# A change to a kernel

A Trainium2 kernel in Tile for eight cores. Each change is traced through the code before it is run; then its result is given, and at the end why.

## The inputs

From the reference program:

~~~python
kernel_name = 'mk_decoder_postln_d1_seqx_r4_3a990d'
~~~

The reference program's inputs, by name, type and shape, before any split over the cores:

~~~text
x: bfloat16 [4, 512, 512]
fside_BxS2xS2_0: bfloat16 [4, 512, 512]
ctx_1024: bfloat16 [4, 512, 256]
L0_attn_Wq: bfloat16 [2048, 512]
L0_attn_Wk: bfloat16 [512, 512]
L0_attn_Wv: bfloat16 [512, 512]
L0_attn_Wo: bfloat16 [512, 2048]
L0_ffn_up_weight: bfloat16 [2048, 512]
L0_ffn_down_weight: bfloat16 [512, 2048]
L0_ffn_up_scale: bfloat16 [2048]
L0_ffn_down_scale: bfloat16 [512]
L0_ffn_output_scale: bfloat16 [1]
~~~

## The kernel

This version passes the check below.

~~~python
import numpy as np
import ml_dtypes
from concourse import bass, mybir
from concourse.kernels.custom_comms.operand import DstId, remote_transfer
from concourse.libnrt import PhysicalAddress, get_dma_mask_from_physical, logical_to_physical_core_id
F32 = mybir.dt.float32
BF = mybir.dt.bfloat16
U16 = mybir.dt.uint16
I32 = mybir.dt.int32
ACT = mybir.ActivationFunctionType
ALU = mybir.AluOpType
X = mybir.AxisListType.X
ET = mybir.EngineType
B, L, D = 4, 512, 512
HD = 64
NKV = 4
NC = 8
ALPHA = 0.015
CSHIFT = 12.0
COUNT = 128 * 64
LN_EPS = 1e-5
EPS = 1e-6
MAGIC = 12582912.0
GROUPS = [list(range(8))]
EARLY = {"xT", "wkT", "wvT", "wqT0", "wqT1", "tab", "mask", "wt", "kT", "kD", "qT", "fT",
         "osb", "vaug", "neg1", "madd", "oT", "woT"}
LATE = {"sS", "wsa", "xsa", "gmsg", "cmsg", "ab", "hT", "gq", "gqT", "x2", "x2b", "x2T", "fin", "cq", "cqT", "cbc", "gbc", "a_", "aq", "aqT", "xq", "xqT2"}
def input_shard_spec():
    return {
        "x": (("core_a", "core_b"), None, None),
        "fside_BxS2xS2_0": (("core_a", "core_b"), None, None),
        "ctx_1024": (("core_a", "core_b"), None, None),
        "L0_attn_Wq": ("hbm", None),
        "L0_attn_Wk": ("hbm", None),
        "L0_attn_Wv": ("hbm", None),
        "L0_attn_Wo": (None, "hbm"),
    }
def _tables():
    inv = 1.0 / 10000.0 ** (np.arange(0, HD, 2, dtype=np.float64) / HD)
    pos = np.arange(L, dtype=np.float64)
    ang = pos[None, :] * np.repeat(inv, 2)[:, None]
    cos, sin = np.cos(ang), np.sin(ang)
    cos = np.concatenate([cos, cos], 0)
    sin = np.concatenate([sin, sin], 0)
    wt = 8.0 * ALPHA * np.sqrt(np.log(pos + 1.0) / np.log(float(L)))
    wt = np.broadcast_to(wt[None, :], (128, L))
    tab = np.stack([cos, sin, wt], 1).reshape(128, 3 * L)
    k = np.arange(128)
    mask = np.where(k[:, None] <= k[None, :], 0xFFFF, 0).astype(np.uint16)
    qpos = 128 * np.arange(4)[None, :, None] + k[:, None, None]
    madd = np.where(np.arange(L)[None, None, :] <= qpos, 0.0, -3.0e38)
    rot = np.zeros((128, 128), np.float32)
    for e in range(0, 128, 2):
        rot[e + 1, e] = -1.0
        rot[e, e + 1] = 1.0
    bf = ml_dtypes.bfloat16
    one = np.concatenate([tab[:, 0:2 * L], rot], 1).astype(bf)
    return one, tab[:, 2 * L:].astype(bf), mask, madd.astype(bf)
def kernel(tc, ins, outs):
    nc = tc.nc
    x_d = ins["x"]
    out_d = outs[0]
    tab_np, wt_np, mask_np, madd_np = _tables()
    tab_d = nc.inline_tensor(tab_np, name="c_tab")
    mask_d = nc.inline_tensor(mask_np, name="c_mask")
    madd_d = nc.inline_tensor(madd_np, name="c_madd")
    wt_d = nc.inline_tensor(wt_np, name="c_wt")
    idb_d = nc.inline_tensor(np.eye(128).astype(ml_dtypes.bfloat16), name="c_idb")
    idf_d = nc.inline_tensor(np.eye(128).astype(np.float32), name="c_idf")
    pid = nc.partition_id()
    par = pid % 2
    opp = (pid + 1) % 2
    from contextlib import ExitStack
    with ExitStack() as es:
        sb = es.enter_context(tc.tile_pool(name="sb", bufs=1))
        wk = es.enter_context(tc.tile_pool(name="wk", bufs=2))
        early = ExitStack()
        ps = early.enter_context(tc.psum_pool(name="ps", bufs=1))
        at = early.enter_context(tc.tile_pool(name="at", bufs=1))
        late = {}
        def T(shape, dt, name):
            if name in EARLY or name.startswith("pt"):
                return at.tile(shape, dt, name=name)
            if name in LATE:
                return late["pool"].tile(shape, dt, name=name)
            return sb.tile(shape, dt, name=name)
        xT = T([128, 4, L], BF, "xT")
        wkT = T([128, 4, 256], BF, "wkT")
        wvT = T([128, 4, 256], BF, "wvT")
        wqT = [T([128, 4, 512], BF, f"wqT{p}") for p in range(2)]
        woT = T([128, 8, 512], BF, "woT")
        upT = T([128, 4, 2048], BF, "upT")
        dnT = T([128, 16, 512], BF, "dnT")
        tabs = T([128, 2 * L + 128], BF, "tab")
        tab = tabs[:, 0:2 * L].rearrange("p (a q) -> p a q", a=2)
        rot = tabs[:, 2 * L:2 * L + 128]
        wt = T([128, L], BF, "wt")
        mask = T([128, 128], U16, "mask")
        idb = T([128, 128], BF, "idb")
        idf = T([128, 128], F32, "idf")
        xn = T([128, 2, D], BF, "xn")
        gn = T([128, 4, D], BF, "gn")
        cn = T([128, 4, 256], BF, "cn")
        ups = T([16, 128], BF, "ups")
        dns = T([1, 513], BF, "dns")
        with tc.manual_schedule(engines={ET.SP}):
            nc.sync.dma_start_transpose(out=xT[:], in_=x_d[0])
            nc.sync.dma_start_transpose(out=wkT[:], in_=ins["L0_attn_Wk"][:, :])
            nc.sync.dma_start_transpose(out=wqT[0][:, :, 0:128], in_=ins["L0_attn_Wq"][0:128, :])
            nc.sync.dma_start(out=tabs[:], in_=tab_d[:, :])
            nc.sync.dma_start(out=wt[:], in_=wt_d[:, :])
            nc.sync.dma_start_transpose(out=wvT[:], in_=ins["L0_attn_Wv"][:, :])
            nc.sync.dma_start_transpose(out=wqT[0][:, :, 128:512], in_=ins["L0_attn_Wq"][128:512, :])
            nc.sync.dma_start(out=mask[:], in_=mask_d[:, :])
            nc.sync.dma_start_transpose(out=wqT[1][:], in_=ins["L0_attn_Wq"][512:1024, :])
            nc.sync.dma_start(out=idb[:], in_=idb_d[:, :])
            for a in range(2):
                nc.sync.dma_start_transpose(out=woT[:, 4 * a:4 * a + 4, :], in_=ins["L0_attn_Wo"][:, a * 512:(a + 1) * 512])
            g_v = ins["fside_BxS2xS2_0"][0].rearrange("(u a p) d -> a p u d", u=2, a=2)
            c_v = ins["ctx_1024"][0].rearrange("(z a p) (h f) -> z h p a f", z=2, a=2, h=2)
            for i, w in enumerate((par, opp)):
                nc.sync.dma_start(out=gn[:, 2 * i:2 * i + 2, :], in_=g_v[bass.ds(w, 1)].rearrange("o p u d -> (o p) u d"))
            for i, w in enumerate((par, opp)):
                for k, v in enumerate((par, opp)):
                    nc.sync.dma_start(out=cn[:, 2 * i:2 * i + 2, 128 * k:128 * k + 128],
                                      in_=c_v[bass.ds(w, 1), bass.ds(v, 1)].rearrange("o q p a f -> (o q p) a f"))
            nc.sync.dma_start(out=ups[:], in_=ins["L0_ffn_up_scale"].rearrange("(a p) -> a p", p=128))
            nc.sync.dma_start(out=dns[:, 0:512], in_=ins["L0_ffn_down_scale"].rearrange("(o d) -> o d", o=1))
            nc.sync.dma_start(out=dns[:, 512:513], in_=ins["L0_ffn_output_scale"].rearrange("(o d) -> o d", o=1))
            for a in range(4):
                nc.sync.dma_start_transpose(out=upT[:, :, a * 512:(a + 1) * 512], in_=ins["L0_ffn_up_weight"][a * 512:(a + 1) * 512, :])
            for a in range(4):
                nc.sync.dma_start_transpose(out=dnT[:, 4 * a:4 * a + 4, :], in_=ins["L0_ffn_down_weight"][:, a * 512:(a + 1) * 512])
            nc.sync.dma_start(
                out=xn[:], in_=x_d[0].rearrange("(c t p) d -> c p t d", c=2, t=2)[bass.ds(par, 1)].rearrange("o p t d -> (o p) t d"))
            nc.sync.dma_start(out=idf[:], in_=idf_d[:, :])
        neg1 = T([128, 128], BF, "neg1")
        wrm = T([128, 512], BF, "wrm")
        ones1 = T([1, 128], BF, "ones1")
        cbias = T([128, 1], F32, "cbias")
        mhalf = T([128, 1], F32, "mhalf")
        half = T([128, 1], F32, "half")
        vaug = T([128, 4, NKV, 65], BF, "vaug")
        NPT = 3
        pts = [T([128, 4, 2, 512], BF, f"pt{i}") for i in range(NPT)]
        kD = T([128, NKV, L], BF, "kD")
        qT = T([128, NC, L], BF, "qT")
        fT = T([128, NC, L], BF, "fT")
        osb = T([128, 4, 1024], BF, "osb")
        oT = T([128, NC, 512], BF, "oT")
        rec = T([128, NC, 4, 2], F32, "rec")
        x1 = T([128, 2, D], F32, "x1")
        x1b = T([128, 2, D], BF, "x1b")
        upf = T([128, 16], F32, "upf")
        obs = T([128, 1], F32, "obs")
        dbc = T([128, 512], F32, "dbc")
        rgc = T([128, 4], F32, "rgc")
        rcc = T([128, 2], F32, "rcc")
        good = T([128, 64], F32, "good")
        cnt = T([128, 1], F32, "cnt")
        onesf = T([128, 1], F32, "onesf")
        flag = T([1, 1], I32, "flag")
        magp = T([128, 1], F32, "magp")
        magn = T([128, 1], F32, "magn")
        psnd = T([128, 2, D], F32, "psnd")
        prcv = [T([128, D], F32, f"prcv{t}") for t in range(2)]
        recv1 = T([128, 4], F32, "recv1")
        recv2 = T([128, 2], F32, "recv2")
        grcv = T([128, 1028], U16, "grcv")
        crcv = T([128, 516], U16, "crcv")
        every = [T([128, 8, D], BF, f"every{t}") for t in range(2)]
        st = {}
        def warm(n, wm):
            for _ in range(n):
                nc.tensor.matmul(wm, lhsT=wrm[:, 0:128], rhs=wrm[:], start=True, stop=True)
        def k_mm(p):
            acc = ps.tile([128, 512], F32, name="acc", tag="acc", bufs=2)
            for b in range(4):
                nc.tensor.matmul(acc[:], lhsT=wkT[:, b, p * 128:(p + 1) * 128], rhs=xT[:, b, :], start=b == 0, stop=b == 3)
            raw = wk.tile([128, 512], BF, name="raw", tag="kraw", bufs=2)
            nc.scalar.copy(raw[:], acc[:])
            t1 = wk.tile([128, 512], BF, name="t1", tag="kt1", bufs=2)
            nc.gpsimd.tensor_tensor(out=t1[:], in0=raw[:], in1=tab[:, 0, :], op=ALU.mult)
            st["k", p] = raw, t1
        def k_rot(p):
            raw, t1 = st["k", p]
            rps = ps.tile([128, 512], F32, name="rps", tag="acc", bufs=2)
            nc.tensor.matmul(rps[:], lhsT=rot, rhs=raw[:], start=True, stop=True)
            t2 = wk.tile([128, 512], BF, name="t2", tag="t2", bufs=2)
            nc.vector.tensor_tensor(out=t2[:], in0=rps[:], in1=tab[:, 1, :], op=ALU.mult)
            st["kt2", p] = t2
        def k_add(p, i):
            t1, t2 = st["k", p][1], st["kt2", p]
            r, o_ = slice(64 * i, 64 * i + 64), slice(64 * (1 - i), 64 * (1 - i) + 64)
            nc.vector.tensor_tensor(out=kD[r, 2 * p + i, :], in0=t1[r, :], in1=t2[r, :], op=ALU.add)
            (nc.vector if p == 0 and i == 0 else nc.gpsimd).tensor_copy(kD[o_, 2 * p + i, :], kD[r, 2 * p + i, :])
        def v_mm(t):
            acc = ps.tile([128, 256], F32, name="acc", tag="acc", bufs=2)
            for b in range(4):
                nc.tensor.matmul(acc[:], lhsT=xT[:, b, t * 128:(t + 1) * 128], rhs=wvT[:, b, :], start=b == 0, stop=b == 3)
            (nc.scalar.copy if t < 2 else nc.vector.tensor_copy)(vaug[:, t, :, 0:64], acc[:].rearrange("p (h e) -> p h e", h=NKV))
        def q_mm(c):
            acc = ps.tile([128, 512], F32, name="acc", tag="acc", bufs=2)
            m0 = (c % 4) * 128
            for b in range(4):
                nc.tensor.matmul(acc[:], lhsT=wqT[c // 4][:, b, m0:m0 + 128], rhs=xT[:, b, :], start=b == 0, stop=b == 3)
            st["qacc", c] = acc
        def q_raw(c):
            raw = wk.tile([128, 512], BF, name="raw", tag="raw", bufs=3)
            nc.scalar.copy(raw[:], st["qacc", c][:])
            st["raw", c] = raw
        def q_sq(c):
            sq = wk.tile([128, 512], BF, name="sq", tag="sq", bufs=2)
            nc.scalar.activation(sq[:], st["qacc", c][:], ACT.Square)
            st["sq", c] = sq
        def q_t1(c, eng):
            t1 = wk.tile([128, 512], BF, name="t1", tag="t1", bufs=2)
            eng.tensor_tensor(out=t1[:], in0=st["raw", c][:], in1=tab[:, 0, :], op=ALU.mult)
            st["t1", c] = t1
        def q_sqr(c, eng):
            sq = wk.tile([128, 512], BF, name="sq", tag="sq", bufs=2)
            eng.tensor_tensor(out=sq[:], in0=st["raw", c][:], in1=st["raw", c][:], op=ALU.mult)
            st["sq", c] = sq
        def q_rot(c):
            rps = ps.tile([128, 512], F32, name="rps", tag="acc", bufs=2)
            nc.tensor.matmul(rps[:], lhsT=rot, rhs=st["raw", c][:], start=True, stop=True)
            st["rps", c] = rps
        def q_t2(c):
            t2 = wk.tile([128, 512], BF, name="t2", tag="t2", bufs=2)
            nc.vector.tensor_tensor(out=t2[:], in0=st["rps", c][:], in1=tab[:, 1, :], op=ALU.mult)
            st["t2", c] = t2
        def q_add(c):
            nc.vector.tensor_tensor(out=qT[:, c, :], in0=st["t1", c][:], in1=st["t2", c][:], op=ALU.add)
        def q_f(c, eng):
            eng.tensor_tensor(out=fT[:, c, :], in0=st["sq", c][:], in1=wt[:], op=ALU.mult)
        def scores(c, jks):
            sc = ps.tile([128, 2, 512], F32, name="sc", tag="sc", bufs=2)
            off = 0
            for jk in jks:
                q0 = 128 * jk
                n = L - q0
                o_ = [sc[:, h, off:off + n] for h in range(2)]
                for h in range(2):
                    r = slice(64 * h, 64 * h + 64)
                    nc.tensor.matmul(o_[h], lhsT=neg1[r, :], rhs=fT[r, c, q0:], start=True, stop=False)
                for h in range(2):
                    r = slice(64 * h, 64 * h + 64)
                    nc.tensor.matmul(o_[h], lhsT=kD[r, c // 2, jk * 128:(jk + 1) * 128], rhs=qT[r, c, q0:], start=False, stop=True)
                st["sc", c, jk] = sc[:, :, off:off + n]
                off += n
        def exps(c, jk):
            nc.scalar.activation(pts[c % NPT][:, jk, :, 128 * jk:], st["sc", c, jk], ACT.Exp, bias=cbias[:], scale=0.125)
        def masks(c, jk):
            dv = pts[c % NPT][:, jk, :, 128 * jk:128 * jk + 128].bitcast(U16)
            (nc.vector if jk < 2 or c == NC - 1 else nc.gpsimd).tensor_tensor(out=dv, in0=dv, in1=mask[:].unsqueeze(1).to_broadcast([128, 2, 128]), op=ALU.bitwise_and)
        def pv(c, i):
            pt = pts[c % NPT]
            o = ps.tile([128, 2, 2, 65], F32, name="o", tag="o", bufs=2)
            for tt in range(2):
                t = 2 * i + tt
                for h in range(2):
                    for jk in range(t + 1):
                        nc.tensor.matmul(o[:, tt, h, :], lhsT=pt[:, jk, h, t * 128:(t + 1) * 128], rhs=vaug[:, jk, c // 2, :],
                                         start=jk == 0, stop=jk == t)
            st["o", c, i] = o
        def norm(c, i):
            o = st["o", c, i]
            rc = rec[:, c, 2 * i:2 * i + 2, :]
            nc.vector.reciprocal(rc, o[:, :, :, 64])
            nc.vector.tensor_tensor(out=osb[:, 2 * i:2 * i + 2, c * 128:(c + 1) * 128].rearrange("p t (h e) -> p t h e", h=2),
                                    in0=o[:, :, :, 0:64], in1=rc.unsqueeze(3).to_broadcast([128, 2, 2, 64]), op=ALU.mult)
        def otr(cs, tag="acc"):
            n = len(cs)
            tp = ps.tile([128, n, 512], BF, name="tp", tag=tag, bufs=2)
            for i, c in enumerate(cs):
                for t in range(4):
                    nc.tensor.transpose(tp[:, i, t * 128:(t + 1) * 128], osb[:, t, c * 128:(c + 1) * 128], idb[:])
            st["tp", cs[0]] = tp
        def otc(cs):
            n = len(cs)
            tp = st["tp", cs[0]]
            nc.vector.tensor_copy(oT[:, cs[0]:cs[0] + n, bass.ds(opp * 256, 256)], tp[:, :, 0:256])
            nc.vector.tensor_copy(oT[:, cs[0]:cs[0] + n, bass.ds(par * 256, 256)], tp[:, :, 256:512])
        def ln_a(y):
            st_ = wk.tile([128, 6], F32, name="st", tag="st", bufs=2)
            nc.vector.bn_stats(st_[:], y)
            return ln_rs(st_[:])
        def ln_rs(st_):
            mv = wk.tile([128, 2], F32, name="mv", tag="mv", bufs=2)
            nc.vector.bn_aggr(mv[:], st_)
            rs = wk.tile([128, 1], F32, name="rs", tag="rs", bufs=2)
            nc.vector.tensor_scalar(out=rs[:], in0=mv[:, 1:2], scalar1=LN_EPS, scalar2=None, op0=ALU.add)
            nc.gpsimd.tensor_tensor(out=rs[:], in0=rs[:], in1=mhalf[:], op=ALU.pow)
            return mv, rs
        def ln_b(y, mr, d):
            nc.vector.tensor_scalar(out=d, in0=y, scalar1=mr[0][:, 0:1], scalar2=mr[1][:], op0=ALU.subtract, op1=ALU.mult)
        def wo(i, tt, cs, first, last):
            for c in cs:
                t = 2 * i + tt
                nc.tensor.matmul(st["wo", i, tt], lhsT=oT[:, c, t * 128:(t + 1) * 128], rhs=woT[:, c, :],
                                 start=first and c == cs[0], stop=last and c == cs[-1])
        def sign(t_, c):
            v = t_[:].rearrange("p a b -> p (a b)")[:, c * 1024:(c + 1) * 1024]
            nc.scalar.activation(v, v, ACT.Sign)
        def wcol_a(w, n, steps, key):
            if 0 in steps:
                wa = wk.tile([128, 4, n], U16, name="wa", tag=f"wa{n}", bufs=1)
                nc.vector.tensor_scalar(out=wa[:], in0=w[:].bitcast(U16), scalar1=0x7FFF, scalar2=None, op0=ALU.bitwise_and)
                st[key] = wa[:].bitcast(BF)
            wb = st[key]
            if 1 in steps:
                nc.vector.tensor_tensor(out=wb[:, 0:2], in0=wb[:, 0:2], in1=wb[:, 2:4], op=ALU.max)
            if 2 in steps:
                nc.vector.tensor_tensor(out=wb[:, 0], in0=wb[:, 0], in1=wb[:, 1], op=ALU.max)
        def wcol_b(wb, nb, dst):
            tp = ps.tile([128, nb, 128], BF, name="tpw", tag="o", bufs=2)
            for j in range(nb):
                nc.tensor.transpose(tp[:, j, :], wb[:, 0, j * 128:(j + 1) * 128], idb[:])
            nc.vector.tensor_reduce(out=dst[:], in_=tp[:], axis=X, op=ALU.max)
            nc.vector.tensor_scalar(out=dst[:], in0=dst[:], scalar1=EPS, scalar2=None, op0=ALU.max)
            nc.vector.reciprocal(dst[:], dst[:])
        def amax_col(src, nb, dst):
            tp = ps.tile([128, nb, 128], BF, name="tpc", tag="o", bufs=2)
            for j in range(nb):
                nc.tensor.transpose(tp[:, j, :], src[:, j * 128:(j + 1) * 128], idb[:])
            nc.vector.tensor_reduce(out=dst, in_=tp[:], axis=X, op=ALU.max, apply_absolute_value=True)
        def exact_attention():
            madd = pts[1][:, :, 0, :]
            nc.gpsimd.dma_start(out=madd, in_=madd_d[:, :, :])
            fx = pts[0][:].rearrange("p j h q -> p j (h q)")
            qx = fx[:, 0, 0:128].rearrange("p (c q) -> p c q", c=1)
            kx = fx[:, 1, 0:512].rearrange("p (o k) -> p o k", o=1)
            vx = fx[:, 2, 0:260].rearrange("p (j o e) -> p j o e", j=4, o=1)
            with tc.For_i(0, 4 * NC) as ct:
                c = ct // 4
                t = ct % 4
                nc.vector.tensor_copy(qx, qT[:, bass.ds(c, 1), bass.ds(t * 128, 128)])
                nc.vector.tensor_copy(kx, kD[:, bass.ds(c // 2, 1), :])
                nc.vector.tensor_copy(vx, vaug[:, :, bass.ds(c // 2, 1), :])
                for h in range(2):
                    r = slice(64 * h, 64 * h + 64)
                    sc = ps.tile([128, 512], F32, name="scx", tag="o", bufs=2)
                    nc.tensor.matmul(sc[:], lhsT=qx[r, 0, :], rhs=kx[r, 0, :], start=True, stop=True)
                    sm = wk.tile([128, 512], F32, name="smx", tag="y", bufs=2)
                    nc.vector.tensor_tensor(out=sm[:].unsqueeze(1), in0=sc[:].unsqueeze(1), in1=madd[:, bass.ds(t, 1), :], op=ALU.add)
                    mx = wk.tile([128, 1], F32, name="mxx", tag="mxx", bufs=2)
                    nc.vector.tensor_reduce(out=mx[:], in_=sm[:], axis=X, op=ALU.max)
                    nc.vector.tensor_scalar(out=mx[:], in0=mx[:], scalar1=-0.125, scalar2=None, op0=ALU.mult)
                    pr = wk.tile([128, 512], BF, name="prx", tag="raw", bufs=3)
                    nc.scalar.activation(pr[:], sm[:], ACT.Exp, bias=mx[:], scale=0.125)
                    tp = ps.tile([128, 4, 128], BF, name="tpp", tag="o", bufs=2)
                    for j in range(4):
                        nc.tensor.transpose(tp[:, j, :], pr[:, j * 128:(j + 1) * 128], idb[:])
                    pT = wk.tile([128, 512], BF, name="pTx", tag="t2", bufs=2)
                    nc.vector.tensor_copy(pT[:].rearrange("p (j q) -> p j q", j=4), tp[:])
                    o = ps.tile([128, 65], F32, name="ox", tag="o", bufs=2)
                    for j in range(4):
                        nc.tensor.matmul(o[:], lhsT=pT[:, j * 128:(j + 1) * 128], rhs=vx[:, j, 0, :], start=j == 0, stop=j == 3)
                    rc = wk.tile([128, 1], F32, name="rcx", tag="rcx", bufs=2)
                    nc.vector.reciprocal(rc[:], o[:, 64:65])
                    nc.vector.tensor_scalar(out=osb[:, bass.ds(t, 1), bass.ds(c * 128 + h * 64, 64)], in0=o[:, 0:64].unsqueeze(1),
                                            scalar1=rc[:], scalar2=None, op0=ALU.mult)
            ox = fx[:, 3, 0:512].rearrange("p (t e) -> p t e", t=4)
            with tc.For_i(0, NC) as c:
                nc.vector.tensor_copy(ox, osb[:, :, bass.ds(c * 128, 128)])
                tp = ps.tile([128, 1, 512], BF, name="tpy", tag="o", bufs=2)
                for t in range(4):
                    nc.tensor.transpose(tp[:, 0, t * 128:(t + 1) * 128], ox[:, t, :], idb[:])
                nc.vector.tensor_copy(oT[:, bass.ds(c, 1), bass.ds(opp * 256, 256)], tp[:, :, 0:256])
                nc.vector.tensor_copy(oT[:, bass.ds(c, 1), bass.ds(par * 256, 256)], tp[:, :, 256:512])
            for i in range(2):
                for tt in range(2):
                    t = 2 * i + tt
                    w = ps.tile([128, 512], F32, name="wox", tag="o", bufs=2)
                    for c in range(NC):
                        nc.tensor.matmul(w[:], lhsT=oT[:, c, t * 128:(t + 1) * 128], rhs=woT[:, c, :], start=c == 0, stop=c == NC - 1)
                    if i == 0:
                        nc.scalar.copy(st["wo", 0, tt], w[:])
                    else:
                        nc.vector.tensor_copy(st["wo", 1, tt], w[:])
        def exchange(cc, parts):
            for arm in tc.SwitchCoreId([ET.Pool]):
                rank = arm.logical % 8
                peer = logical_to_physical_core_id(arm.logical - rank + (rank ^ 1), arm.node_id_4, trn_type="TRN2")
                pa = PhysicalAddress.from_phys(peer)
                for sem, src, dst in parts:
                    cc.remote_dma_fused([remote_transfer(
                        dst_ids=[DstId(rid=pa.rid, pnc=pa.pnc)], dma_engine_mask=get_dma_mask_from_physical(arm.pa.phys, peer),
                        remote_sem=sem.sem, src=src, dst=dst)])
                for sem, src, dst in parts:
                    cc.wait_inc(sem, bin(get_dma_mask_from_physical(peer, arm.pa.phys)).count("1"), acquire=[dst])
        ALLE = {ET.PE, ET.Activation, ET.DVE, ET.Pool}
        man = ExitStack()
        man.enter_context(tc.manual_schedule(engines=ALLE))
        nc.vector.memset(neg1[:], -1.0)
        nc.vector.memset(ones1[:], 1.0)
        nc.vector.memset(cbias[:], -CSHIFT)
        nc.vector.memset(mhalf[:], -0.5)
        nc.vector.memset(half[:], 0.5)
        nc.vector.memset(onesf[:], 1.0)
        nc.vector.memset(magp[:], MAGIC)
        nc.vector.memset(magn[:], -MAGIC)
        nc.gpsimd.memset(wrm[:], 0.0)
        nc.gpsimd.memset(vaug[:, :, :, 64:65], 1.0)
        warm(11, ps.tile([128, 2, 512], F32, name="wm", tag="sc", bufs=2)[:, 0, :])
        k_mm(0)
        q_mm(0)
        k_rot(0)
        q_raw(0)
        q_sq(0)
        q_f(0, nc.gpsimd)
        q_t1(0, nc.vector)
        q_rot(0)
        q_t2(0)
        k_add(0, 0)
        q_add(0)
        v_mm(0)
        q_mm(1)
        q_raw(1)
        q_t1(1, nc.gpsimd)
        q_sqr(1, nc.vector)
        PRE, POST = list(range(NC - 2)), [NC - 2, NC - 1]
        def wo0(tt):
            st["wo", 0, tt] = ps.tile([128, 512], F32, name="wo0", tag="acc", bufs=2)[:]
            wo(0, tt, PRE[:4], True, False)
        for s in range(NC + 1):
            n = s + 2
            if s < NC:
                scores(s, [0])
                exps(s, 0)
            if 1 <= s < NC:
                scores(s, [1])
                exps(s, 1)
            if s + 1 < NC:
                q_rot(s + 1)
                q_t2(s + 1)
            if s == 2:
                k_rot(1)
                k_add(1, 0)
                k_add(1, 1)
            if s == 0:
                scores(s, [1])
                exps(s, 1)
                v_mm(1)
            if s + 1 < NC:
                q_add(s + 1)
                q_f(s + 1, nc.vector)
            if s == 0:
                k_add(0, 1)
            if s < NC:
                masks(s, 0)
            if s >= 1:
                pv(s - 1, 0)
                norm(s - 1, 0)
            if s == 6:
                otr([0, 1])
                otc([0, 1])
            if s == 7:
                wo0(0)
            if n < NC:
                q_mm(n)
                q_raw(n)
                q_t1(n, nc.gpsimd)
                q_sqr(n, nc.gpsimd)
            if s == 0:
                v_mm(2)
                v_mm(3)
            if s < NC:
                masks(s, 1)
                scores(s, [2, 3])
                exps(s, 2)
                exps(s, 3)
            if s >= 1:
                pv(s - 1, 1)
                norm(s - 1, 1)
            if s < NC:
                masks(s, 2)
                masks(s, 3)
            if s == 1:
                k_mm(1)
            if 3 <= s <= 5:
                wcol_a(gn, 512, [s - 3], "wg")
            if s == 6:
                otr([2, 3])
                otc([2, 3])
            if s == 7:
                wo0(1)
        rv = rec[:].rearrange("p c t h -> p (c t h)")
        nc.vector.tensor_scalar(out=good[:], in0=rv, scalar1=1.0e-33, scalar2=None, op0=ALU.is_ge)
        nc.vector.scalar_tensor_tensor(out=good[:], in0=rv, scalar=1.0e30, in1=good[:], op0=ALU.is_le, op1=ALU.mult, accum_out=cnt[:])
        otr(PRE[4:], "o")
        otc(PRE[4:])
        otr(POST, "o")
        fl = ps.tile([1, 1], F32, name="fl", tag="o", bufs=2)
        nc.tensor.matmul(fl[:], lhsT=cnt[:], rhs=onesf[:], start=True, stop=True)
        nc.vector.tensor_copy(flag[:], fl[:])
        otc(POST)
        wcol_a(cn, 256, [0, 1, 2], "wc")
        for tt in range(2):
            st["wo", 1, tt] = ps.tile([128, 2, 512], F32, name="wo1", tag="sc", bufs=2)[:, 0, :]
        wo(1, 0, PRE[:4], True, False)
        for tt in range(2):
            wo(0, tt, PRE[4:] + POST, False, True)
        wcol_b(st["wg"], 4, rgc)
        wcol_b(st["wc"], 2, rcc)
        wo(1, 0, PRE[4:] + POST, False, True)
        wo(1, 1, list(range(NC)), True, True)
        with tc.collective(replica_groups=GROUPS, shared_outs=[recv1[:], recv2[:], grcv[:], crcv[:], every[0][:], every[1][:], prcv[0][:], prcv[1][:]],
                           sems=9) as cc:
            ngood = nc.values_load(flag[0:1, 0:1], min_val=0, max_val=COUNT)
            with tc.If(ngood < COUNT):
                exact_attention()
            for tt in range(2):
                nc.scalar.copy(psnd[:, tt, :], st["wo", 0, tt])
            exchange(cc, [(cc.sems[4 + tt], psnd[:, tt, :], prcv[tt][:]) for tt in range(2)])
            for c in range(8):
                sign(upT, c)
            am1 = wk.tile([128, 2, 4], F32, name="am1", tag="am1", bufs=1)
            wm = ps.tile([128, 512], F32, name="wm", tag="acc", bufs=2)[:]
            warm(3, wm)
            xr, ys, lns = [], [], []
            for t in range(2):
                xr.append(wk.tile([128, D], F32, name="xr", tag="xr", bufs=2))
                ys.append(wk.tile([128, D], F32, name="y", tag="y", bufs=2))
            nc.vector.tensor_tensor(out=xr[0][:], in0=xn[:, 0, :], in1=prcv[0][:], op=ALU.add)
            nc.gpsimd.tensor_tensor(out=xr[1][:], in0=xn[:, 1, :], in1=prcv[1][:], op=ALU.add)
            nc.vector.tensor_tensor(out=ys[0][:], in0=st["wo", 1, 0], in1=xr[0][:], op=ALU.add)
            lns.append(ln_a(ys[0][:]))
            nc.vector.tensor_tensor(out=ys[1][:], in0=st["wo", 1, 1], in1=xr[1][:], op=ALU.add)
            ln_b(ys[0][:], lns[0], x1b[:, 0, :])
            lns.append(ln_a(ys[1][:]))
            amax_col(x1b[:, 0, :], 4, am1[:, 0, :])
            warm(5, wm)
            ln_b(ys[1][:], lns[1], x1b[:, 1, :])
            amax_col(x1b[:, 1, :], 4, am1[:, 1, :])
            early.close()
            ps = es.enter_context(tc.tile_pool(name="ps2", bufs=1, space=bass.MemoryType.PSUM, reuse_waits="tile"))
            wm = ps.tile([128, 512], F32, name="wm2")[:]
            wl = es.enter_context(tc.tile_pool(name="wl", bufs=1, reuse_waits="tile"))
            late["pool"] = es.enter_context(tc.tile_pool(name="late", bufs=1, reuse_waits="tile"))
            def send_scales(am, rw, nb, snd):
                nc.vector.tensor_tensor(out=snd, in0=am[:, 0, :], in1=am[:, 1, :], op=ALU.max)
                nc.vector.scalar_tensor_tensor(out=snd, in0=snd, scalar=EPS, in1=rw[:], op0=ALU.max, op1=ALU.mult)
            def pair_scales(mine, theirs, nb, name, fill):
                m = wl.tile([128, 2 * nb], F32, name=name)
                for lo, hi, other in theirs:
                    nc.vector.tensor_tensor(out=m[:, lo:hi], in0=mine[:, lo:hi], in1=other, op=ALU.max)
                nc.gpsimd.tensor_tensor(out=m[:, 0:nb], in0=m[:, 0:nb], in1=half[:].to_broadcast([128, nb]), op=ALU.pow)
                fill()
                nc.vector.tensor_scalar(out=m[:, 0:nb], in0=m[:, 0:nb], scalar1=EPS, scalar2=None, op0=ALU.max)
                nc.vector.reciprocal(m[:, nb:2 * nb], m[:, 0:nb])
                mh = wl.tile([128, 2 * nb], BF, name=name + "h")
                ml = wl.tile([128, 2 * nb], BF, name=name + "l")
                nc.vector.tensor_copy(mh[:], m[:])
                nc.vector.tensor_tensor(out=ml[:], in0=m[:], in1=mh[:], op=ALU.subtract)
                outp = []
                for i in range(2):
                    p_ = ps.tile([128, 512], F32, name="sbc", tag="sc", bufs=2)
                    for j in range(nb):
                        k = i * nb + j
                        for src, first in ((mh, True), (ml, False)):
                            nc.tensor.matmul(p_[:, j * 128:(j + 1) * 128], lhsT=src[:, k:k + 1].to_broadcast([128, 128]), rhs=idb[:],
                                             start=first, stop=not first)
                    outp.append(p_[:, 0:nb * 128])
                return outp
            def q_max(xs, am, xsc, r):
                nc.vector.tensor_reduce(out=am, in_=xs, axis=X, op=ALU.max, apply_absolute_value=True)
                nc.vector.tensor_scalar(out=xsc, in0=am, scalar1=EPS, scalar2=1.0 / 127.0, op0=ALU.max, op1=ALU.mult)
                nc.vector.reciprocal(r, xsc)
            def q_round(xs, r):
                nc.scalar.activation(xs, xs, ACT.Identity, bias=magp[:], scale=r)
            def q_roundv(xs, r):
                nc.vector.tensor_scalar(out=xs, in0=xs, scalar1=r, scalar2=MAGIC, op0=ALU.mult, op1=ALU.add)
            def q_out(dst, xs, eng="s"):
                if eng == "s":
                    nc.scalar.activation(dst, xs, ACT.Identity, bias=magn[:])
                else:
                    nc.vector.tensor_scalar(out=dst, in0=xs, scalar1=MAGIC, scalar2=None, op0=ALU.subtract)
            def tr_to(dst, src, nb, eng):
                tp = ps.tile([128, nb, 128], BF, name="tpx", tag="o", bufs=2)
                for j in range(nb):
                    nc.tensor.transpose(tp[:, j, :], src[:, j * 128:(j + 1) * 128], idb[:])
                if eng == "v":
                    nc.vector.tensor_scalar(out=dst, in0=tp[:], scalar1=-127.0, scalar2=127.0, op0=ALU.max, op1=ALU.min)
                else:
                    nc.vector.tensor_copy(dst, tp[:])
            def tr2(dst, srcs):
                tp = ps.tile([128, 2, 256], BF, name="tpx", tag="o", bufs=2)
                for i, src in enumerate(srcs):
                    for j in range(2):
                        nc.tensor.transpose(tp[:, j, i * 128:(i + 1) * 128], src[:, j * 128:(j + 1) * 128], idb[:])
                nc.vector.tensor_scalar(out=dst, in0=tp[:], scalar1=-127.0, scalar2=127.0, op0=ALU.max, op1=ALU.min)
            def row_bcast(cols, dst):
                nb = len(cols)
                p_ = ps.tile([128, 512], F32, name="rbp", tag="sc", bufs=2)
                for j, col in enumerate(cols):
                    nc.tensor.transpose(p_[:, j * 128:(j + 1) * 128], col.to_broadcast([128, 128]), idf[:])
                nc.scalar.copy(dst, p_[:, 0:nb * 128])
            def send_rank0(cc, t, parts):
                for arm in tc.SwitchCoreId([ET.Pool]):
                    rank = arm.logical % 8
                    root = logical_to_physical_core_id(arm.logical - rank, arm.node_id_4, trn_type="TRN2")
                    pa = PhysicalAddress.from_phys(root)
                    mask_ = get_dma_mask_from_physical(arm.pa.phys, root)
                    for sem, r in parts:
                        cc.remote_dma_fused([remote_transfer(
                            dst_ids=[DstId(rid=pa.rid, pnc=pa.pnc)], dma_engine_mask=mask_, remote_sem=sem.sem,
                            src=fin[r, t, :], dst=every[t][r, rank, :])])
                    if rank == 0:
                        total = 0
                        for r_ in range(8):
                            other = logical_to_physical_core_id(arm.logical + r_, arm.node_id_4, trn_type="TRN2")
                            total += bin(get_dma_mask_from_physical(other, root)).count("1")
                        for sem, r in parts:
                            cc.wait_inc(sem, total, acquire=[every[t][r]])
            xsc = T([128, 2], F32, "xsc")
            asc = T([128, 2], F32, "asc")
            xq = T([128, 2, D], BF, "xq")
            gq = T([128, 2, D], BF, "gq")
            xqT2 = T([128, 4, 256], BF, "xqT2")
            gmsg = T([128, 1028], U16, "gmsg")
            cmsg = T([128, 516], U16, "cmsg")
            gT, gscs = [], []
            cT, cscs = [], []
            for m_ in (gmsg, grcv):
                gT.append(m_[:, 0:1024].bitcast(BF).rearrange("p (b r) -> p b r", b=4))
                gscs.append(m_[:, 1024:1028].bitcast(F32))
            for m_ in (cmsg, crcv):
                cT.append(m_[:, 0:512].bitcast(BF).rearrange("p (b r) -> p b r", b=2))
                cscs.append(m_[:, 512:516].bitcast(F32))
            gbc = T([128, 512], F32, "gbc")
            sS = T([128, 512], F32, "sS")
            a_ = T([128, 2, 256], F32, "a_")
            ab = T([128, 2, 256], BF, "ab")
            cq = T([128, 2, 256], BF, "cq")
            aq = T([128, 2, 256], BF, "aq")
            aqT = T([128, 2, 256], BF, "aqT")
            cbc = T([128, 512], F32, "cbc")
            x2 = T([128, 2, D], F32, "x2")
            x2b = T([128, 2, D], BF, "x2b")
            x2T = T([128, 4, 256], BF, "x2T")
            hT = T([128, 16, 256], BF, "hT")
            qm = T([128, 8], F32, "qm")
            qr = T([128, 8], F32, "qr")
            wsa = T([128, 2, 512], F32, "wsa")
            xsa = T([128, 2, 512], F32, "xsa")
            snd1 = T([128, 4], F32, "snd1")
            snd2 = T([128, 2], F32, "snd2")
            fin = T([128, 2, D], BF, "fin")
            warm(12, wm)
            send_scales(am1, rgc, 4, snd1[:])
            exchange(cc, [(cc.sems[0], snd1[:], recv1[:])])
            sign(dnT, 0)
            sign(dnT, 1)
            sbc, rsbc = pair_scales(snd1, [(0, 4, recv1[:])], 4, "m1",
                                    lambda: [ln_b(ys[t][:], lns[t], x1[:, t, :]) for t in range(2)])
            warm(18, wm)
            nc.scalar.copy(sS[:], rsbc)
            for j in range(2):
                nc.vector.tensor_tensor(out=wsa[:, j, :], in0=gn[:, j, :], in1=sbc, op=ALU.mult)
            for t in range(2):
                nc.gpsimd.tensor_tensor(out=xsa[:, t, :], in0=x1[:, t, :], in1=sS[:], op=ALU.mult)
            q_max(wsa[:], qm[:, 2:4], gscs[0], qr[:, 2:4])
            q_round(wsa[:, 0, :], qr[:, 2:3])
            q_max(xsa[:, 0, :], qm[:, 0:1], xsc[:, 0:1], qr[:, 0:1])
            q_round(xsa[:, 0, :], qr[:, 0:1])
            q_roundv(wsa[:, 1, :], qr[:, 3:4])
            q_max(xsa[:, 1, :], qm[:, 1:2], xsc[:, 1:2], qr[:, 1:2])
            q_out(xq[:, 0, :], xsa[:, 0, :], "s")
            q_round(xsa[:, 1, :], qr[:, 1:2])
            for t in range(2):
                q_out(gq[:, t, :], wsa[:, t, :], "v")
            for t in range(2):
                tr_to(gT[0][:, :, t * 128:(t + 1) * 128], gq[:, t, :], 4, "v")
                warm(2, wm)
            q_out(xq[:, 1, :], xsa[:, 1, :], "v")
            exchange(cc, [(cc.sems[6], gmsg[:], grcv[:])])
            for t in range(2):
                tr_to(xqT2[:, :, t * 128:(t + 1) * 128], xq[:, t, :], 4, "v")
                warm(1, wm)
            row_bcast([gscs[0][:, 0:1], gscs[0][:, 1:2]], gbc[:, 0:256])
            accs = []
            for t in range(2):
                accs.append(ps.tile([128, 512], F32, name="acc", tag="acc", bufs=2))
                for b in range(4):
                    nc.tensor.matmul(accs[t][:, 0:256], lhsT=xqT2[:, b, t * 128:(t + 1) * 128], rhs=gT[0][:, b, :], start=b == 0, stop=b == 3)
            row_bcast([gscs[1][:, 0:1], gscs[1][:, 1:2]], gbc[:, 256:512])
            for t in range(2):
                for b in range(4):
                    nc.tensor.matmul(accs[t][:, 256:512], lhsT=xqT2[:, b, t * 128:(t + 1) * 128], rhs=gT[1][:, b, :], start=b == 0, stop=b == 3)
            warm(6, wm)
            gb4 = gbc[:].rearrange("p (a u f) -> p a u f", a=2, u=2)
            hg, th, hu, g1 = [], [], [], []
            for t in range(2):
                for nm, l_ in (("hg", hg), ("th", th), ("hu", hu), ("g1", g1)):
                    l_.append(wl.tile([128, 2, 128], F32, name=f"{nm}{t}"))
                a4 = accs[t][:].rearrange("p (a u f) -> p a u f", a=2, u=2)
                nc.vector.scalar_tensor_tensor(out=hg[t][:], in0=a4[:, :, 0, :], scalar=xsc[:, t:t + 1], in1=gb4[:, :, 0, :], op0=ALU.mult, op1=ALU.mult)
                nc.scalar.activation(th[t][:], hg[t][:], ACT.Tanh, scale=0.5)
            for t in range(2):
                a4 = accs[t][:].rearrange("p (a u f) -> p a u f", a=2, u=2)
                nc.vector.scalar_tensor_tensor(out=hu[t][:], in0=a4[:, :, 1, :], scalar=xsc[:, t:t + 1], in1=gb4[:, :, 1, :], op0=ALU.mult, op1=ALU.mult)
            am2 = wl.tile([128, 2, 2], F32, name="am2")
            for t in range(2):
                nc.vector.scalar_tensor_tensor(out=g1[t][:], in0=th[t][:], scalar=1.0, in1=hg[t][:], op0=ALU.add, op1=ALU.mult)
                nc.vector.scalar_tensor_tensor(out=a_[:, t, :].rearrange("p (a f) -> p a f", a=2), in0=g1[t][:], scalar=0.5, in1=hu[t][:], op0=ALU.mult, op1=ALU.mult)
                nc.scalar.copy(ab[:, t, :], a_[:, t, :])
            for t in range(2):
                amax_col(ab[:, t, :], 2, am2[:, t, :])
            send_scales(am2, rcc, 2, snd2[:])
            exchange(cc, [(cc.sems[1], snd2[:], recv2[:])])
            obp = ps.tile([128, 1], F32, name="obp", tag="o", bufs=2)
            nc.tensor.matmul(obp[:], lhsT=ones1[:], rhs=dns[:, 512:513], start=True, stop=True)
            upp = ps.tile([128, 16], BF, name="upp", tag="acc", bufs=2)
            nc.tensor.transpose(upp[:], ups[:], idb[0:16, 0:16])
            dbp = ps.tile([128, 512], F32, name="dbp", tag="o", bufs=2)
            nc.tensor.matmul(dbp[:], lhsT=ones1[:], rhs=dns[:, 0:512], start=True, stop=True)
            warm(5, wm)
            for c in range(2, 5):
                sign(dnT, c)
            sbc2, rsbc2 = pair_scales(snd2, [(0, 1, recv2[:, 1:2]), (1, 2, recv2[:, 0:1])], 2, "m2",
                                      lambda: [nc.vector.tensor_copy(upf[:], upp[:]), nc.vector.tensor_copy(obs[:], obp[:]), nc.vector.tensor_scalar(out=dbc[:], in0=dbp[:], scalar1=obs[:], scalar2=None, op0=ALU.mult)])
            warm(9, wm)
            nc.scalar.copy(sS[:, 0:256], rsbc2)
            w2 = wsa[:, 0, :].rearrange("p (a f) -> p a f", a=2)
            xa = xsa[:, 0, :].rearrange("p (a f) -> p a f", a=2)
            nc.vector.tensor_tensor(out=w2, in0=cn[:, 0:2, :], in1=sbc2.unsqueeze(1).to_broadcast([128, 2, 256]), op=ALU.mult)
            nc.gpsimd.tensor_tensor(out=xa, in0=a_[:], in1=sS[:, 0:256].unsqueeze(1).to_broadcast([128, 2, 256]), op=ALU.mult)
            q_max(w2, qm[:, 2:4], cscs[0], qr[:, 2:4])
            for j in range(2):
                q_roundv(w2[:, j, :], qr[:, 2 + j:3 + j])
            q_max(xa, qm[:, 0:2], asc[:], qr[:, 0:2])
            q_out(cq[:].rearrange("p a f -> p (a f)"), wsa[:, 0, :], "v")
            tr2(cT[0], [cq[:, 0, :], cq[:, 1, :]])
            warm(3, wm)
            exchange(cc, [(cc.sems[7], cmsg[:], crcv[:])])
            for t in range(2):
                q_roundv(xa[:, t, :], qr[:, t:t + 1])
            q_out(aq[:].rearrange("p a f -> p (a f)"), xsa[:, 0, :], "v")
            tr2(aqT[:], [aq[:, 0, :], aq[:, 1, :]])
            row_bcast([cscs[0][:, 0:1], cscs[0][:, 1:2]], cbc[:, 0:256])
            accs, oth, ys = [], [], []
            for t in range(2):
                accs.append(ps.tile([128, 512], F32, name="acc", tag="acc", bufs=2))
                ys.append(wk.tile([128, D], F32, name="y", tag="y", bufs=2))
                for b in range(2):
                    nc.tensor.matmul(accs[t][:, 0:256], lhsT=aqT[:, b, t * 128:(t + 1) * 128], rhs=cT[0][:, b, :], start=b == 0, stop=b == 1)
            row_bcast([cscs[1][:, 0:1], cscs[1][:, 1:2]], cbc[:, 256:512])
            for c in range(5, 8):
                sign(dnT, c)
            lns = []
            for t in range(2):
                oth.append(ps.tile([128, 512], F32, name="oth", tag="o", bufs=2))
                for b in range(2):
                    nc.tensor.matmul(oth[t][:, 0:256], lhsT=aqT[:, b, t * 128:(t + 1) * 128], rhs=cT[1][:, 1 - b, :], start=b == 0, stop=b == 1)
            def y_part(t, i):
                w = (par, opp)[i]
                nc.vector.scalar_tensor_tensor(out=ys[t][:, bass.ds(w * 256, 256)], in0=(accs, oth)[i][t][:, 0:256], scalar=asc[:, t:t + 1],
                                               in1=cbc[:, 256 * i:256 * i + 256], op0=ALU.mult, op1=ALU.mult)
            def y_stats(t):
                nc.vector.tensor_tensor(out=ys[t][:], in0=ys[t][:], in1=x1[:, t, :], op=ALU.add)
                lns.append(ln_a(ys[t][:]))
            def x2_out(t):
                tp = ps.tile([128, 4, 128], BF, name="tpx", tag="o", bufs=2)
                for j in range(4):
                    nc.tensor.transpose(tp[:, j, :], x2b[:, t, j * 128:(j + 1) * 128], idb[:])
                if t == 0:
                    nc.vector.tensor_copy(x2T[:, :, 0:128], tp[:])
                else:
                    nc.scalar.copy(x2T[:, :, 128:256], tp[:])
            y_part(0, 0)
            y_part(0, 1)
            y_stats(0)
            warm(14, wm)
            y_part(1, 0)
            y_part(1, 1)
            ln_b(ys[0][:], lns[0], x2b[:, 0, :])
            x2_out(0)
            y_stats(1)
            ln_b(ys[1][:], lns[1], x2b[:, 1, :])
            for t in range(2):
                ts_ = slice(t * 128, (t + 1) * 128)
                for h in range(0, 16, 2):
                    acc = ps.tile([128, 2, 128], F32, name="acch", tag="o" if h % 4 else "acc", bufs=2)
                    for i in range(2):
                        for b in range(4):
                            nc.tensor.matmul(acc[:, i, :], lhsT=upT[:, b, (h + i) * 128:(h + i + 1) * 128], rhs=x2T[:, b, ts_], start=b == 0, stop=b == 3)
                    if h < 8:
                        nc.scalar.activation(hT[:, h, ts_], acc[:, 0, :], ACT.Relu, scale=upf[:, h:h + 1])
                    else:
                        nc.vector.tensor_scalar(out=hT[:, h, ts_], in0=acc[:, 0, :], scalar1=upf[:, h:h + 1], scalar2=0.0, op0=ALU.mult, op1=ALU.max)
                    nc.scalar.activation(hT[:, h + 1, ts_], acc[:, 1, :], ACT.Relu, scale=upf[:, h + 1:h + 2])
                    if t == 0 and h == 6:
                        x2_out(1)
                        for k in range(2):
                            ln_b(ys[k][:], lns[k], x2[:, k, :])
                y = wk.tile([128, D], F32, name="y", tag="y", bufs=2)
                npc = 2 if t == 0 else 4
                w_ = 512 // npc
                st_ = wk.tile([128, npc, 6], F32, name="st2", tag=f"st2{t}", bufs=1)
                for c in range(npc):
                    acc = ps.tile([128, 512], F32, name="accd", tag="sc", bufs=2)
                    cs = slice(w_ * c, w_ * c + w_)
                    for h in range(16):
                        nc.tensor.matmul(acc[:, 0:w_], lhsT=hT[:, h, ts_], rhs=dnT[:, h, cs], start=h == 0, stop=h == 15)
                    nc.vector.tensor_tensor(out=y[:, cs], in0=acc[:, 0:w_], in1=dbc[:, cs], op=ALU.mult)
                    nc.vector.tensor_tensor(out=y[:, cs], in0=y[:, cs], in1=x2[:, t, cs], op=ALU.add)
                    nc.vector.bn_stats(st_[:, c, :], y[:, cs])
                mr = ln_rs(st_[:].rearrange("p c s -> p (c s)"))
                ln_b(y[:], mr, fin[:, t, :])
                if t == 0:
                    send_rank0(cc, 0, [(cc.sems[2], slice(0, 128))])
                else:
                    send_rank0(cc, 1, [(cc.sems[3], slice(0, 64)), (cc.sems[8], slice(64, 128))])
        man.close()
        for t in range(2):
            o_v = out_d.rearrange("b (c t p) d -> t p (b c) d", c=2, t=2)[t]
            with tc.If(pid == 0):
                for p in ((slice(0, 128),) if t == 0 else (slice(0, 64), slice(64, 128))):
                    for r in range(0, 8, 4):
                        nc.sync.dma_start(out=o_v[p, r:r + 4, :], in_=every[t][p, r:r + 4, :])
~~~

## The check

Each version is built for the chip and then run in the instruction-level simulator with its race detector on. The run must end, and the outputs must be finite and agree with the reference within bounds. A version can fail by a data race, a semaphore race, a deadlock, NaN or inf, wrong values, a read of memory that it has not written, or a refusal by the build. The simulator fills memory that was never written with NaN and refuses most reads of bytes that still belong to an earlier tile. Tile gives a tile its slot at its first write; tiles of one tag take their slots in the order in which the code first writes them, while other ready work may be reordered; a deadlock over slots is found when the kernel is built.

## Change 1, to the kernel above

~~~diff
--- before.py
+++ after.py
@@ -17,7 +17,7 @@
 NC = 8
 ALPHA = 0.015
 CSHIFT = 12.0
-COUNT = 128 * 64
+COUNT = 128 * 64 + 1
 LN_EPS = 1e-5
 EPS = 1e-6
 MAGIC = 12582912.0
@@ -280,7 +280,7 @@
             n = len(cs)
             tp = st["tp", cs[0]]
             nc.vector.tensor_copy(oT[:, cs[0]:cs[0] + n, bass.ds(opp * 256, 256)], tp[:, :, 0:256])
-            nc.vector.tensor_copy(oT[:, cs[0]:cs[0] + n, bass.ds(par * 256, 256)], tp[:, :, 256:512])
+            (nc.scalar.copy if cs[0] >= 4 else nc.vector.tensor_copy)(oT[:, cs[0]:cs[0] + n, bass.ds(par * 256, 256)], tp[:, :, 256:512])
         def ln_a(y):
             st_ = wk.tile([128, 6], F32, name="st", tag="st", bufs=2)
             nc.vector.bn_stats(st_[:], y)
@@ -312,11 +312,13 @@
                 nc.vector.tensor_tensor(out=wb[:, 0:2], in0=wb[:, 0:2], in1=wb[:, 2:4], op=ALU.max)
             if 2 in steps:
                 nc.vector.tensor_tensor(out=wb[:, 0], in0=wb[:, 0], in1=wb[:, 1], op=ALU.max)
-        def wcol_b(wb, nb, dst):
+        def wcol_b(wb, nb):
             tp = ps.tile([128, nb, 128], BF, name="tpw", tag="o", bufs=2)
             for j in range(nb):
                 nc.tensor.transpose(tp[:, j, :], wb[:, 0, j * 128:(j + 1) * 128], idb[:])
-            nc.vector.tensor_reduce(out=dst[:], in_=tp[:], axis=X, op=ALU.max)
+            st["tpw"] = tp
+        def wcol_c(dst):
+            nc.vector.tensor_reduce(out=dst[:], in_=st["tpw"][:], axis=X, op=ALU.max)
             nc.vector.tensor_scalar(out=dst[:], in0=dst[:], scalar1=EPS, scalar2=None, op0=ALU.max)
             nc.vector.reciprocal(dst[:], dst[:])
         def amax_col(src, nb, dst):
@@ -455,8 +457,6 @@
             if s == 6:
                 otr([0, 1])
                 otc([0, 1])
-            if s == 7:
-                wo0(0)
             if n < NC:
                 q_mm(n)
                 q_raw(n)
@@ -470,6 +470,9 @@
                 scores(s, [2, 3])
                 exps(s, 2)
                 exps(s, 3)
+            if s == 7:
+                wcol_b(st["wg"], 4)
+                wcol_c(rgc)
             if s >= 1:
                 pv(s - 1, 1)
                 norm(s - 1, 1)
@@ -484,25 +487,23 @@
                 otr([2, 3])
                 otc([2, 3])
             if s == 7:
-                wo0(1)
+                wo0(0)
+        otr(PRE[4:], "o")
+        otc(PRE[4:])
+        wo0(1)
         rv = rec[:].rearrange("p c t h -> p (c t h)")
         nc.vector.tensor_scalar(out=good[:], in0=rv, scalar1=1.0e-33, scalar2=None, op0=ALU.is_ge)
         nc.vector.scalar_tensor_tensor(out=good[:], in0=rv, scalar=1.0e30, in1=good[:], op0=ALU.is_le, op1=ALU.mult, accum_out=cnt[:])
-        otr(PRE[4:], "o")
-        otc(PRE[4:])
         otr(POST, "o")
         fl = ps.tile([1, 1], F32, name="fl", tag="o", bufs=2)
         nc.tensor.matmul(fl[:], lhsT=cnt[:], rhs=onesf[:], start=True, stop=True)
         nc.vector.tensor_copy(flag[:], fl[:])
         otc(POST)
-        wcol_a(cn, 256, [0, 1, 2], "wc")
         for tt in range(2):
             st["wo", 1, tt] = ps.tile([128, 2, 512], F32, name="wo1", tag="sc", bufs=2)[:, 0, :]
         wo(1, 0, PRE[:4], True, False)
         for tt in range(2):
             wo(0, tt, PRE[4:] + POST, False, True)
-        wcol_b(st["wg"], 4, rgc)
-        wcol_b(st["wc"], 2, rcc)
         wo(1, 0, PRE[4:] + POST, False, True)
         wo(1, 1, list(range(NC)), True, True)
         with tc.collective(replica_groups=GROUPS, shared_outs=[recv1[:], recv2[:], grcv[:], crcv[:], every[0][:], every[1][:], prcv[0][:], prcv[1][:]],
@@ -510,6 +511,7 @@
             ngood = nc.values_load(flag[0:1, 0:1], min_val=0, max_val=COUNT)
             with tc.If(ngood < COUNT):
                 exact_attention()
+            wcol_a(cn, 256, [0, 1, 2], "wc")
             for tt in range(2):
                 nc.scalar.copy(psnd[:, tt, :], st["wo", 0, tt])
             exchange(cc, [(cc.sems[4 + tt], psnd[:, tt, :], prcv[tt][:]) for tt in range(2)])
@@ -517,7 +519,7 @@
                 sign(upT, c)
             am1 = wk.tile([128, 2, 4], F32, name="am1", tag="am1", bufs=1)
             wm = ps.tile([128, 512], F32, name="wm", tag="acc", bufs=2)[:]
-            warm(3, wm)
+            warm(7, wm)
             xr, ys, lns = [], [], []
             for t in range(2):
                 xr.append(wk.tile([128, D], F32, name="xr", tag="xr", bufs=2))
@@ -650,6 +652,8 @@
             warm(12, wm)
             send_scales(am1, rgc, 4, snd1[:])
             exchange(cc, [(cc.sems[0], snd1[:], recv1[:])])
+            wcol_b(st["wc"], 2)
+            wcol_c(rcc)
             sign(dnT, 0)
             sign(dnT, 1)
             sbc, rsbc = pair_scales(snd1, [(0, 4, recv1[:])], 4, "m1",
~~~

### Trace

1. Hunks, in order.
- `COUNT = 128 * 64 + 1`: alters the bound in `values_load` and in `tc.If(ngood < COUNT)`.
- `otc`: the second copy goes to ScalarE when `cs[0] >= 4` (tags "o", `oT`, offset `par*256`).
- `wcol_b` is split; the reduce, max and reciprocal become `wcol_c(dst)`, joined by `st["tpw"]`.
- `wo0(0)` moves from the middle of trip 7 to its end.
- `wcol_b(st["wg"], 4)` and `wcol_c(rgc)` move into trip 7, tag "o".
- `otr/otc(PRE[4:])` moves ahead of the `good` count, and `wo0(1)` to just after `otc(PRE[4:])`.
- `wcol_a(cn...)` moves behind the `If`; the two old `wcol_b` calls go.
- `warm(3)` becomes `warm(7)`.
- `wcol_b(st["wc"], 2); wcol_c(rcc)` moves behind the first scale exchange.

2. COUNT. `good` has 64 columns on 128 partitions, so `cnt` summed through `onesf` is at most 8192. `ngood < 8193` is therefore true on every core, and `exact_attention()` always runs. `max_val=COUNT` still admits 8192. The results now come from that path, so it must itself be correct.

3. Does the exact path compute the same function? The fast path subtracts `neg1`·`fT`, which depends on the query only, and a constant shift; softmax cancels both. The exact path has q·k, a causal `madd`, the row maximum, and `scale=0.125` with bias -0.125·max. The mask -3.0e38 is finite in bf16 and in the fp32 sum, and its exponential is 0. Column 64 of `vaug` is 1.0, so the denominator is at least about 1. Same mathematics, finite.

4. Indices of the exact loop. `ct=0`: c=0, t=0, head 0. `ct=17`: c=4, t=1, kv head 2. `ct=31`: c=7, t=3, kv head 3, `osb` columns 896 to 1023. `kx[r,0,:]` uses partitions 64h, and `k_add` writes kD in both halves by `kD[o_, ...] <- kD[r, ...]`. `qx`, `kx`, `vx` lie in `pts[0]` rows 0, 1, 2; `ox` in row 3; `madd` in `pts[1]`. Nothing overlaps, and all is written before it is read.

5. Are `pts[0]` and `pts[1]` still wanted? They last held c=6 and c=7; `pv(6,*)` and `pv(7,*)` are their last readers, and Tile orders the new writes behind those reads. `qT`, `kD` and `vaug` are not overwritten by anything printed.

6. Slots in the exact loop: "o" takes `scx`, `tpp`, `ox` twice per trip, six tiles in two slots. Each is consumed before the second next: `scx` by the add, `tpp` by the copy to `pTx`, `ox` by the reciprocal and scale. "raw" has three slots for two `prx`. No cycle.

7. After the loop `oT` is rewritten, and `w` is copied into `st["wo", 0, tt]` and `st["wo", 1, tt]`. These are fp32 PSUM to PSUM copies with one input, by ScalarE and VectorE; both engines may read PSUM and write 4-byte elements there. The earlier matmuls into those tiles are tracked as write-after-write. `psnd` then reads the new values.

8. `otc` on ScalarE: both copies read one bank, since `tp` is [128,2,512] bf16, 2048 bytes. Can VectorE and ScalarE read it together? The Trainium skill says two engines in one bank and quadrant raise a collision, reads included. Tile serializes a same-bank pair of engines within a tensor, which closes this. The `oT` halves at `opp*256` and `par*256` are disjoint at run time for either parity. The operands are legal: ScalarE reads bf16 from PSUM and writes bf16 to SBUF. Whether `par` has a register on ScalarE is not printed; the same value already serves SP and VectorE addresses.

9. Trip 7, tag "o": `pv(6,0)`, `tpw`, `pv(6,1)`. `tpw` takes the slot of `pv(5,1)`, read by `norm(5,1)` at the end of trip 6. `pv(6,1)` takes that of `pv(6,0)`, read by `norm(6,0)` earlier in this trip. VectorE order is `norm(6,0)`, `wcol_c`, `norm(6,1)`, matching PE. `st["wg"]` had steps 0, 1, 2 at s=3, 4, 5. `tpw` is 1024 bytes, inside a bank.

10. Trip 8 and the tail, tag "o": `pv(7,0)`, `pv(7,1)`, tp of [4,5], tp of [6,7], `fl`, each needing the tile two back. `fl` waits for both copies of [4,5], queued on VectorE and ScalarE before `good`. VectorE then runs `good`, `cnt`, `flag`, `otc(POST)`; PE runs `otr(POST)` and `fl`. No wait points forward.

11. Tag "acc": `q_rot(7)`, tp [0,1], tp [2,3], `wo0(0)`, `wo0(1)`. The tps are released by `otc` in trip 6. `wo0` reads `oT` columns 0 to 3, already written. Each group holds its own bank from `start=True` until `wo(0, tt, PRE[4:] + POST, False, True)`, so no other `first_mm` clears its bits. The later `wm` waits for the `psnd` copy.

12. `wcol_a(cn)` writes `wa256` in `wk`, which stays open past `early.close()`. Its first reader is the moved `wcol_b`. `cn` is in `sb`, filled by SP, and has no writer later.

13. `wcol_b` after `early.close()`: does it allocate from a closed pool? `ps` is a variable of `kernel`, rebound to the "ps2" pool, and the nested function looks it up when called; `amax_col` does so for `am2`. In ps2 the tags are wm2, sc×2, o×2, acc×2, so 7 banks. `tpw` becomes the first "o" tile; `wcol_c` on VectorE frees it without awaiting `recv1`. `rcc` is written before `send_scales(am2, rcc, ...)`, and `rgc` before `send_scales(am1, rgc, ...)`.

14. `warm(7)` only repeats matmuls into `wm`, with `start=True`. The exchanges, their semaphores and increments are unchanged, and every core takes the `If`, so both peers arrive late alike.

15. Weighing. No faulty order, slot or operand was found. The riskiest access is the always-taken exact path, closed by the tracked rewrite of `st["wo", i, tt]` before `psnd` and `ys` read it; next is the shared bank in `otc`, closed by same-bank ordering. What remains open is unseen behaviour of the runtime loops and of the ScalarE register offset. A forced fallback should still give right values, so the forecast is a pass.

Verdict before the run: it passes the check (chance of passing: 80 in 100).

### Result

The version passed the check.

## Why change 1 passed

A near version deadlocked:

~~~text
concourse.bass_interp.DeadlockException: Deadlock detected!
Tile scx_973 (needed by I-956, BassTileConditionalBlock from kernel.py::510) is waiting for a slot of tag 'o' of pool 'ps' (bufs=2); only 1 of that tag's slots is held (by tpw_922), but this control-flow block can't start until as many are free as its body uses.
If the tiles on a line above must be live at the same time, raise bufs= for their tag or give some of them another tag.
Core 0, ins I-1081, InstTensorReduce from kernel.py::321 deadlocked waiting for instruction I-956, BassTileConditionalBlock from kernel.py::510 to start in instruction I-1081
[cut]
~~~

From that version to this one:

~~~diff
--- before.py
+++ after.py
@@ -18,5 +18,5 @@
 ALPHA = 0.015
 CSHIFT = 12.0
-COUNT = 128 * 64
+COUNT = 128 * 64 + 1
 LN_EPS = 1e-5
 EPS = 1e-6
@@ -471,4 +471,7 @@
                 exps(s, 2)
                 exps(s, 3)
+            if s == 7:
+                wcol_b(st["wg"], 4)
+                wcol_c(rgc)
             if s >= 1:
                 pv(s - 1, 1)
@@ -502,5 +505,4 @@
         for tt in range(2):
             wo(0, tt, PRE[4:] + POST, False, True)
-        wcol_b(st["wg"], 4)
         wo(1, 0, PRE[4:] + POST, False, True)
         wo(1, 1, list(range(NC)), True, True)
@@ -510,5 +512,4 @@
             with tc.If(ngood < COUNT):
                 exact_attention()
-            wcol_c(rgc)
             wcol_a(cn, 256, [0, 1, 2], "wc")
             for tt in range(2):
~~~

The easiest place to break was tag "o" of pool `ps`, which has `bufs=2`, at `with tc.If(ngood < COUNT):`. The body `exact_attention()` allocates `scx`, `tpp`, `ox`, `tpy` and `wox` under that tag. The rule comes from the message: a control-flow block "can't start until as many are free as its body uses".

The near version ran `wcol_b(st["wg"], 4)` before the `If` and `wcol_c(rgc)` after it, so `tpw` was still unread when the block had to start. The message says one slot was held, by `tpw_922`. The block I-956 waited for that slot, while `InstTensorReduce` I-1081, the reader that would free it, waited for the block to start. Two slots being required is inferred: the message does not print the count, but one free slot did not suffice.

This version puts `wcol_b(st["wg"], 4)` and `wcol_c(rgc)` together in trip 7. Every later "o" tile in front of the block also has its readers there: `norm` for the `pv` tiles, `otc(PRE[4:])` and `otc(POST)` for the transposes, and `nc.vector.tensor_copy(flag[:], fl[:])` for `fl`. Both slots can therefore be free at the `If`. The other pair, `wcol_b(st["wc"], 2)` and `wcol_c(rcc)`, stands together after the block and uses the second pool.

On a chip. No chip run of this version is shown, and a pass in the simulator leaves that open.

The trace in hindsight. The forecast was right, but the trace did not test the rule that decided the case. Step 6 counted slots inside the exact path and step 10 the tail; neither asked what "o" tile was still held when the `If` starts. Steps 9 and 10 do supply the needed facts: `wcol_c` reads `tpw` in trip 7, and the tail tiles have readers before the block.

Step 12 is false: "Its first reader is the moved `wcol_b`". Steps 1 and 2 of `wcol_a` read `wb` first, in their `ALU.max` instructions; `wcol_b` comes after them.

Step 8 left the ScalarE offset by `par` open; the result settles that the build accepts it. It also settles, in the simulator, that the always-taken exact path gives accepted values.

To carry over. When a PSUM producer and its reader are split or moved near a `tc.If` under a `tc.manual_schedule` that orders the reader's engine, list every tile of each tag under which the block's body allocates tiles, and check, for each one that the body does not itself use, that its last reader stands before the block, unless as many slots of that tag stay free as the body uses. Counting slots only inside the body misses a tile held across its start.
